# A change to a kernel

A Trainium2 kernel in raw Bass. Each change is traced through the code before it is run; then its result is given, and at the end why.

## The kernel

This version passes the check below. Parts that the changes do not touch are left out, as marked.

~~~python
from contextlib import ExitStack
import concourse.bass as bass
from concourse import mybir
F32 = mybir.dt.float32
I32 = mybir.dt.int32
F16 = mybir.dt.float16
BF16 = mybir.dt.bfloat16
ALU = mybir.AluOpType
ACT = mybir.ActivationFunctionType
AX = mybir.AxisListType
P = 128
CH = 4
# ... lines 13 to 32 left out
def gnn_stack(nc, t, out):
    N = t["x"].shape[0]
    E = t["src"].shape[0]
    H0 = t["L0_gnn_W1"].shape[1] // P
    H1 = t["L1_gnn_W1"].shape[1] // P
# ... lines 38 to 42 left out
    TN = 125
    TP = 2
    PN = TN * TP
    NT = N // TN
    NP = N // PN
# ... lines 48 to 55 left out
    AH = RING * HALF
    AW = AH * W
    TB = 2
    NS = NIT // TB
# ... lines 60 to 63 left out
    assert N % PN == 0 and NP % 2 == 1 and FULL == NG - 1 and 0 < TAIL < HE and TAIL % CW == 0
# ... lines 65 to 67 left out
    with ctx:
# ... lines 69 to 72 left out
        def sems(name, n):
            return [sem(f"{name}{i}") for i in range(n)]
# ... lines 75 to 78 left out
        x1_d = dram("x1_rows", (N, P))
        x2_d = dram("x2_rows", (N, P))
# ... lines 81 to 142 left out
        high_low = wide[:, 0, 0:NQ * P].bitcast(F16).rearrange("p (k q f) -> p k q f", k=2, f=P)
        scale = sb("scale", [P, 2])
        tmax = sb("tmax", [P, SL])
        pow2 = sb("pow2", [1, 2])
        ident = sb("ident", [P, P])
        ones = sb("ones", [P, P])
        fill_i, mark_i = (wide_f[0:1, (15 + n) * 1024:(15 + n) * 1024 + GE].bitcast(I32) for n in range(2))
        missed = sb("missed", [P, NG])
        xb = sb("xb", [TN, 2, TP, P])
        yb = sb("yb", [TN, 2, TP, ROW3])
# ... lines 153 to 158 stand in the diff
        hT_f = hT[:, :, :, :].rearrange("p s m n -> p (s m n)")
        key_1h = [a[:, n * CW * KW // 2:(n + 1) * CW * KW // 2].bitcast(F16).rearrange("p (c k) -> p c k", k=KW)
                  for a in (key_1h, hT_f) for n in range(2)]
        st = sb("st", [TN, 2, TP, 6])
        mv = sb("mv", [TN, 2, TP, 2])
        rstd = sb("rstd", [TN, 2, TP])
        norm_eps = sb("norm_eps", [P, 1])
        w01 = sb("w01", [P, 2, H0 * P])
        w02 = sb("w02", [P, H0, P])
        w11 = sb("w11", [P, H1 * P])
        w12 = sb("w12", [P, H1, P])
        w21 = sb("w21", [P, 2, H1 * P])
        w22 = sb("w22", [P, H1, 2, P])
# ... lines 172 to 177 left out
        col = sb("col", [P, 32])
        b01, b11, g11, e11, b12, g12, e12, b21, gatb = (0, 4, 6, 8, 10, 11, 12, 13, 15)
        eps1 = col[:, 20:21]
        row2 = sb("row2", [1, 4, P])
        ln_gb = sb("ln_gb", [TN, 2, P])
        bn1 = sb("bn1", [P, H1, NP, 6])
        bn2 = sb("bn2", [P, NP, 6])
        bnm = sb("bnm", [P, H1 + 1, 2])
        bns = sb("bns", [P, H1 + 1, 2])
# ... lines 187 to 194 left out
        beg_i = sb("beg_i", [TN, NT], I32)
        end_i = sb("end_i", [TN, NT], I32)
        push = sb("push", [TN, NT, 2 * HEADS])
        psum6 = sb("psum6", [TN, 2, TP, HEADS])
        wloop = sb("wloop", [TN, NT, HEADS])
        ends = sb("ends", [P, 2, 2, 2 * HEADS])
        goes = sb("goes", [2 * HEADS, 2, P])
        carry = sb("carry", [2 * HEADS, 2, P + 1])
        start = sb("start", [P, 16])
        allc = sb("allc", [P, 2])
# ... lines 205 to 211 stand in the diff
        ps_z = [ps[5 + s][0:TN, 0:TP * 2 * P].rearrange("p (t k f) -> p t k f", t=TP, k=2) for s in range(2)]
        ps_a = [ps[4 + i][:, 128:128 + HALF * HEADS * W] for i in range(RING)]
        ps_n = [ps[4 + i][0:NSUM, 0:HALF * W] for i in range(RING)]
        ps_k = [[ps[2 * s + k] for k in range(2)] for s in range(2)]
        ps_d = [ps[s][:, 0:TB * AW] for s in range(2)]
        ps_x = ps[0][:, 0:HEADS * W]
        ps_xn = ps[0][0:1 + EF, 256:256 + W]
        ps_m = ps[7]
        ps_v = [ps[1 + s][0:TN, 0:TP * 2 * HEADS].rearrange("p (t k) -> p t k", t=TP) for s in range(2)]
        ps_l = [[ps[1 + 2 * s + k][0:TN, 0:HEADS * P] for k in range(TP)] for s in range(2)]
# ... lines 222 to 229 left out
        rows_loaded = sems("rows_loaded", RING)
        rows_landed = sems("rows_landed", RING)
# ... lines 232 to 235 left out
        adj_stored = sems("adj_stored", 2)
        slice_in = sems("slice_in", SL)
# ... lines 238 to 251 left out
        ea_landed = sems("ea_landed", RING)
        att_landed = sems("att_landed", RING)
        xe_stored = sems("xe_stored", RING)
        as_stored = sems("as_stored", RING)
# ... lines 256 to 281 left out
        ea_tail = sem("ea_tail")
        node_rc = sem("node_rc")
        node_dve = sem("node_dve")
        node_pe = sem("node_pe")
        dst_ready = sem("dst_ready")
        bn_var = sem("bn_var")
        bn_root = sem("bn_root")
        bn_ready = sem("bn_ready")
        x_iota = sem("x_iota")
        x_wrap = sem("x_wrap")
# ... lines 292 to 297 stand in the diff
        class Stage:
            def __init__(self, name, kinds, loads=0, stores=0):
                def of(kind):
                    return sem(f"{name}_{kind}") if kind in kinds.split() else None
                self.landed0 = list(pair_counts[0])
                self.stored0 = list(pair_counts[1])
                self.stores = stores
                for s in range(2):
                    pair_counts[0][s] += 16 * loads * ((NP + 1 - s) // 2)
                    pair_counts[1][s] += 16 * stores * ((NP + 1 - s) // 2)
                self.T = of("T")
                self.xT = of("xT")
                self.a = of("a")
                self.H = of("H")
                self.h = of("h")
                self.Y = of("Y")
                self.step = of("step")
                self.done = of("done")
            def landed(self, s, u):
                return pair_landed[s], self.landed0[s] + 16 * (u + 1)
            def stored(self, s, n):
                return pair_stored[s], self.stored0[s] + 16 * self.stores * n
        d0 = Stage("d0", "T xT H h Y step done", loads=1, stores=1)
        d1a = Stage("d1a", "T a H h done", loads=1)
        d1b = Stage("d1b", "xT h Y done")
        d1c = Stage("d1c", "xT Y step done", loads=1, stores=1)
        d2a = Stage("d2a", "T xT a H h Y done", loads=1, stores=2)
        d2b = Stage("d2b", "T xT a H h Y step done", loads=1, stores=1)
        d3 = Stage("d3", "T xT a Y step done", loads=1, stores=1)
        L0, C3 = range(2)
        LEAD = 3
        SUMMED = lambda a: a * NG
        ONEHOTS = lambda a: a * (NG + LEAD)
        FREED = lambda a: HALF * (RING + a * NG)
        PIECES = -(-N // 512)
        SCALED = (1, 1, 2)
        def arrived(a, i, u):
# ... lines 335 to 347 stand in the diff
            return a[:, bass.ds(PN * q, PN)]
        def group_of(a, g):
            return a.rearrange("(g h p c) f -> p g h c f", h=HALF, p=P, c=CW)[:, bass.ds(g, 1), :, :, :]
        def slot_of(a):
            return a.rearrange("p (i h c) f -> p i h c f", h=HALF, c=CW)
        def batch_pair(t, s):
            return adj_d[bass.ds(TB * t, TB), :, QS * AW * s:QS * AW * (s + 1)].rearrange("b r w -> r b w")
        KEY_PARTS = ((0, -(-NQ // 2)), (-(-NQ // 2), NQ))
        def slices_in(s, k):
            return 16 * k * (NS + (2 if s == SL - 1 else 1))
# ... lines 358 to 379 left out
        def _(sp):
# ... lines 381 to 401 left out
            def load_tail(i, first_done, done):
                sp.dma_start(packed[i][:, 0:CW, :], ea0[FULL * GE:FULL * GE + HE, :].rearrange("(p c) f -> p c f", c=CW)
                             ).then_inc(first_done, 16)
                if first_done is not done:
                    sp.wait_ge(first_done, 16)
                sp.dma_start(packed[i][0:TAIL_P, CW:CH, :], ea0[E - TAIL:E, :].rearrange("(p c) f -> p c f", c=CW)
                             ).then_inc(done, 16)
# ... lines 409 to 411 left out
            def next_ea(u):
                sp.wait_ge(parts_ready, 5 * u + 2)
                for i in range(RING):
                    if isinstance(u, int) and RING * (u + 1) + i == FULL:
# ... lines 416 to 421 left out
            with sp.Fori(1, NIT - 2) as u:
# ... lines 423 to 439 left out
            def missing_groups(load, last):
                sp.wait_ge(dst_ready, 1)
                sp.reg_load(miss, missing_i[0:1, NG:NG + 1])
                with sp.If(sp.snap(miss, min_val=0, max_val=EP) > 0):
# ... lines 444 to 449 left out
                    with sp.Fori(0, NG - 1) as g:
# ... lines 451 to 469 left out
            def load_rows(s_, a, free=None):
                def body(q, u, s, first):
                    if not first:
                        sp.wait_ge(free or s_.done, q - 1)
                    sp.dma_start(xb[:, s:s + 1, :, :], tiles_of(a, q)).then_inc(pair_landed[s], 16)
                pairs(sp, body)
            def stored(s_):
                for s in range(2):
                    sp.wait_ge(*s_.stored(s, (NP + 1 - s) // 2))
            def load_dense(k, a):
# ... lines 480 to 492 left out
                with sp.Fori(1, NS) as t:
                    for s in range(SL):
                        sp.wait_ge(slice_used, SL * (NS * k + t - 1) + s + 1)
                        load_slice(t, s)
            load_rows(d0, t["x"])
            sp.wait_ge(d0.done, NP)
            stored(d0)
            for n in range(2):
                sp.wait_ge(adj_stored[n], 16 * NIT // 2)
            sp.wait_ge(prep_dve, 9)
            sp.wait_ge(push_zeroed, 16 * 2 * HEADS)
# ... lines 504 to 510 stand in the diff
            load_rows(d1c, x1_d)
            sp.wait_ge(node_rc, 1)
            sp.dma_start(rcnt_d.rearrange("(j p) -> j p", p=TN), rcB[:, :]).then_inc(sums_out, 16)
            sp.wait_ge(sums_out, 32)
            sp.wait_ge(d1c.done, NP)
# ... lines 516 to 522 stand in the diff
            load_rows(d2b, q_d, d2b.h)
            def store_xe(g, i):
                for h in range(HALF):
                    sp.dma_start(group_of(xe_d, g)[:, :, h, :, :], rows[:, i:i + 1, CW * h:CW * (h + 1), 0:P]).then_inc(xe_stored[i], 16)
            for n in range(3):
                sp.wait_ge(d2b.done, NP)
                sp.dma_start(DI[n], dst_d[n:n + EP].rearrange("(p j) -> p j", p=P)).then_inc(scan_in, 16)
            sp.wait_ge(pushed, 16 * NT)
            sp.dma_start(PU, push_d.rearrange("(p j) h -> p (j h)", p=P)).then_inc(scan_in, 16)
            with sp.Fori(0, NIT) as u:
                for i in range(RING):
# ... lines 534 to 548 left out
            with sp.Fori(1, NIT) as u:
# ... lines 550 to 554 left out
            load_rows(d3, t3_d)
        @block.gpsimd
        def _(pool):
            pool.memset(ident[:, :], 0.0).then_inc(consts, 1)
# ... lines 559 to 567 left out
            pool.affine_select(out=ident[:, :], in_=ident[:, :], compare_op=ALU.not_equal, fill=1.0, base=0,
# ... lines 569 to 581 left out
            def stored(s_):
                for s in range(2):
                    pool.wait_ge(*s_.stored(s, (NP + 1 - s) // 2))
            def store_rows(s_, jobs):
                def body(q, u, s, first):
                    pool.wait_ge(s_.done, q + 1)
                    for buf, a, width in jobs:
                        pool.dma_start(tiles_of(a, q, width), buf[:, s:s + 1, :, 0:width]).then_inc(pair_stored[s], 16)
                pairs(pool, body)
                stored(s_)
# ... lines 592 to 596 left out
            def gather_chunk(i, c, table, width, done):
                pool.indirect_dma_start(out=packed[i][:, c, :] if width == P else rows[:, i, c, :], out_offset=None, in_=table,
                                        in_offset=bass.IndirectOffsetOnAxis(ap=idx[:, i, c:c + 1], axis=0)).then_inc(done, 16)
            def gather(table, width):
                with pool.Fori(0, NIT):
# ... lines 602 to 607 left out
            def missing_groups(table, width=P):
                pool.wait_ge(dst_ready, 1)
                pool.reg_load(miss, missing_i[0:1, NG:NG + 1])
                with pool.If(pool.snap(miss, min_val=0, max_val=EP) > 0):
                    with pool.Fori(0, NG) as g:
# ... lines 613 to 629 left out
            def onehots_b(u=None):
                for i in range(RING):
                    if u is None:
# ... lines 633 to 641 left out
            def split(u, s):
                whole = ea[:, :, :, :].rearrange("p i c f -> p (i c) f")
                part = [parts[:, s, :, 1 + EF * n:1 + EF * (n + 1)] for n in range(3)]
                if isinstance(u, int):
# ... lines 646 to 649 left out
                for n in range(3):
# ... lines 651 to 653 left out
                    if not (isinstance(u, int) and u + n == 0):
# ... lines 655 to 660 left out
            with pool.Fori(0, NIT // 2 - 1) as k:
# ... lines 662 to 665 left out
            store_rows(d0, [(yb, x1_d, P)])
            missing_groups(x1_d)
            store_rows(d1c, [(yb, x2_d, P)])
            missing_groups(x2_d)
            store_rows(d2a, [(yb, z_d, P), (zb, q_d, P)])
            missing_groups(z_d)
            pool.wait_ge(push_zeroed, 16 * 2 * HEADS)
            for q in range(NP):
                pool.wait_ge(d2b.done, q + 1)
                pool.dma_start(tiles_of(t3_d, q, ROW3), yb[:, q % 2:q % 2 + 1, :, 0:ROW3]).then_inc(pair_stored[q % 2], 16)
# ... lines 676 to 688 left out
            def store_out(q, u, s, first):
                pool.wait_ge(d3.done, q + 1)
                pool.dma_start(tiles_of(out, q), yb[:, s:s + 1, :, 0:P]).then_inc(pair_stored[s], 16)
            pairs(pool, store_out)
            stored(d3)
        @block.scalar
        def _(act):
# ... lines 696 to 698 left out
            def load_col(at, src, n):
                load(col[:, at:at + n], src.rearrange("(m p) -> p m", p=P))
# ... lines 701 to 704 left out
            with nc.allow_non_contiguous_dma(reason="biases by feature"):
                load(w01[:, :, :], t["L0_gnn_W1"].rearrange("(k p) m -> p k m", p=P))
                load(w02[:, :, :], t["L0_gnn_W2"].rearrange("(k p) m -> p k m", p=P))
                load_col(b01, t["L0_gnn_b1"], H0)
# ... lines 709 to 714 left out
                for at, name, n in ((b11, "L1_gnn_b1", H1), (g11, "L1_gnn_g1", H1), (e11, "L1_gnn_be1", H1),
                                    (b12, "L1_gnn_b2", 1), (g12, "L1_gnn_g2", 1), (e12, "L1_gnn_be2", 1),
                                    (b21, "L2_gnn_b1", H1), (gatb, "L3_gnn_gat_bias", HEADS)):
                    load_col(at, t[name], n)
                load(eps1, t["L1_gnn_eps"].to_broadcast([P, 1]))
                load(w21[:, 0, :], t["L2_gnn_W1_l"])
                load(w21[:, 1, :], t["L2_gnn_W1_r"])
# ... lines 722 to 728 left out
            def copy_batch(u, v, s, first):
                if not first:
                    act.wait_ge(adj_stored[s], 16 * v)
                for n in range(AH):
                    act.wait_ge(key_summed, 4 + AH * u + n + 1)
                    for k, (lo, hi) in enumerate(KEY_PARTS):
                        op = act.activation(part_a[s][:, lo:hi, W * n:W * (n + 1)],
                                            ps_k[n % 2][k][:, 0:(hi - lo) * W].rearrange("p (q w) -> p q w", w=W), ACT.Copy)
# ... lines 737 to 745 left out
            with act.Fori(1, NIT // 2 - 1) as v:
                for n in range(2):
                    copy_batch(2 * v + n, v, n, False)
            for n in range(2):
                copy_batch(NIT - 2 + n, NIT // 2 - 1, n, False)
            for n in range(2):
                act.wait_ge(adj_stored[n], 16 * NIT // 2)
            act.wait_ge(key_ready, NH + HALF)
            load(w3[:, :, :].rearrange("p h c -> p (h c)"), t["L3_gnn_W"])
            load(lin[:, :, :], t["L3_gnn_lin_W"].rearrange("(h p) m -> p h m", p=P))
            for n, name in enumerate(("L3_gnn_att_src", "L3_gnn_att_dst")):
                load(att_b[:, n, :, :].rearrange("p h c -> p (h c)"),
                     t[name].rearrange("h c -> (h c)").unsqueeze(0).to_broadcast([P, HEADS * P]))
# ... lines 759 to 781 stand in the diff
                for s in range(SL):
                    act.wait_ge(slice_in[s], slices_in(s, k) + (32 if s == SL - 1 else 16))
                    act.activation(high_low[:, 0, QS * s:QS * (s + 1), :].rearrange("p q f -> p (q f)"), table[:, s, 0:QS * P],
                                   ACT.Copy, scale=scale[:, 0:1]).then_inc(high_ready, 1)
            high_parts(0)
            def hidden1(q, u, s, first):
                for m in range(H1):
                    act.wait_ge(d1a.H, H1 * q + m + 1)
                    act.activation(blk(wide[:, m, :], q), ps_h[2 * s + m], ACT.Identity,
                                   bias=col[:, b11 + m:b11 + m + 1]).then_inc(d1a.h, 1)
            act.wait_ge(sums_out, 16)
            pairs(act, hidden1)
            def norm1(q, u, s, first):
                if not first:
                    act.wait_ge(d1b.Y, q - 1)
                for m in range(H1):
                    act.activation(hT[:, s, m, :], blk(wide[:, m, :], q), ACT.Relu, bias=bns[:, m, 1:2],
                                   scale=bns[:, m, 0:1]).then_inc(d1b.h, 1)
            act.wait_ge(bn_var, 1)
            act.activation(bns[:, 0:H1, 1], bns[:, 0:H1, 1], ACT.Sqrt, bias=norm_eps[:, :]).then_inc(bn_root, 1)
            act.wait_ge(bn_ready, 1)
            pairs(act, norm1)
            def deviations1(q, s):
                deviations(d1c, s, 7 * q + 6)
            def norm2(q, u, s, first):
                if not first:
                    act.wait_ge(d1c.Y, q - 1)
                act.activation(xT[:, s, :], blk(wide[:, 0, :], q), ACT.Identity, bias=bns[:, H1, 1:2],
                               scale=bns[:, H1, 0:1]).then_inc(d1c.xT, 1)
                if not (first and s == 0):
                    deviations1(q - 1, 1 - s)
            act.wait_ge(bn_var, 2)
            act.activation(bns[:, H1, 1:2], bns[:, H1, 1:2], ACT.Sqrt, bias=norm_eps[:, :]).then_inc(bn_root, 1)
            act.wait_ge(bn_ready, 2)
# ... lines 816 to 822 stand in the diff
                act.wait_ge(d2b.T, q + 1)
                act.activation(xT[:, s, :], ps_t[s], ACT.Copy).then_inc(d2b.xT, 1)
            pairs(act, x3T)
            ea16 = t["edge_attr_16"]
            def load_ea(g, i):
                act.dma_start(slot_of(ea[:, i, :, :]), group_of(ea16[0:FULL * GE, :], g)).then_inc(ea_landed[i], 16)
            def load_ea_tail(i, n):
                act.dma_start(ea[:, i, 0:CW, :], ea16[FULL * GE:FULL * GE + HE, :].rearrange("(p c) k -> p c k", c=CW)
                              ).then_inc(ea_tail, 16)
                act.wait_ge(ea_tail, 16 * n)
# ... lines 833 to 839 left out
            with act.Fori(0, NIT - 2) as u:
# ... lines 841 to 861 left out
            def operands3(q, u, s, first):
                act.wait_ge(d3.T, q + 1)
                if not first:
                    act.wait_ge(d3.Y, q - 1)
                act.activation(xT[:, s, :], ps_t[s], ACT.Copy).then_inc(d3.xT, 1)
                act.activation(aT[:, s, :, :], wide[:, :, bass.ds(PN * q, PN)], ACT.Copy).then_inc(d3.a, 1)
                if not (first and s == 0):
                    deviations3(q - 1, 1 - s)
            pairs(act, operands3)
            deviations3(NP - 1, 0)
        @block.tensor
        def _(pe):
# ... lines 874 to 881 left out
            for n in range(2):
                pe.wait_ge(prep_dve, n + 1)
                for c in range(CW):
                    for j in range(HJ):
                        mm = pe.transpose(ps[2 * n + c][:, HR * j:HR * (j + 1)],
                                          lists_f[n][:, j, :].rearrange("r (p c) -> r c p", c=CW)[:, c, :], ident[0:HR, 0:HR])
# ... lines 888 to 891 left out
            pe.matmul(ps[6][0:1, 0:NG], ones[:, 0:1], missed[:, :], start=True, stop=True).then_inc(prep_pe, 1)
# ... lines 893 to 897 left out
            def sums(a, sums_too=False, weigh=False, adjacency=False):
# ... lines 899 to 936 left out
                with pe.Fori(0, NIT // steps) as k:
# ... lines 938 to 942 left out
            def missing_groups(loaded=False, sums_too=False, weigh=False):
                pe.reg_load(miss, missing_i[0:1, NG:NG + 1])
                with pe.If(pe.snap(miss, min_val=0, max_val=EP) > 0):
                    with pe.Fori(0, NG) as g:
                        pe.reg_load(miss, missing_i[0:1, bass.ds(g, 1)])
                        with pe.If(pe.snap(miss, min_val=0, max_val=GE) > 0):
# ... lines 949 to 954 left out
                            with pe.Fori(0, NK):
# ... lines 956 to 966 left out
            def scale_products():
                pe.wait_ge(table_max, 1)
                pe.transpose(ps_m[0:1, 0:P], tmax[:, 0:1], ident[:, :]).then_inc(scale_pe, 1)
                pe.wait_ge(table_max, 2)
                pe.matmul(ps_m[:, P:P + 2], ones[0:1, 0:P], pow2[:, :], start=True, stop=True).then_inc(scale_pe, 1)
            def dense(k):
# ... lines 973 to 977 left out
                        pe.wait_ge(slice_in[s], slices_in(s, k) + (32 if s == SL - 1 else 16) + 16 * (t + 1))
                        for q in range(QS):
                            for part in range(2):
                                mm = pe.matmul(ps_d[b], high_low[:, part, QS * s + q, :], slices[:, s, :, AW * q:AW * (q + 1)],
                                               start=(s == 0 and q == 0 and part == 0),
                                               stop=(s == SL - 1 and q == QS - 1 and part == 1))
                        mm.then_inc(slice_used, 1)
                for b in range(2):
                    dense_step(b, b, True)
                with pe.Fori(1, NS // 2) as v:
# ... lines 988 to 997 stand in the diff
            pe.wait_ge(w_in, 16 * w_loads.n)
            def layer0(q, u, s, first):
                transpose_rows(d0, q, u, s)
                pe.wait_ge(d0.xT, q + 1)
                for m in range(H0):
                    if not (first and s == 0):
                        pe.wait_ge(d0.h, H0 * (q - 1) + m + 1)
                    pe.matmul(ps_h[m], w01[:, 0, m * P:(m + 1) * P], blk(wide[:, 2, :], q), start=True, stop=False)
                    pe.matmul(ps_h[m], w01[:, 1, m * P:(m + 1) * P], xT[:, s, :], start=False, stop=True).then_inc(d0.H, 1)
                pe.wait_ge(d0.h, H0 * (q + 1))
                if not first:
                    pe.wait_ge(d0.done, q - 1)
                for k in range(TP):
                    for m in range(H0):
                        pe.matmul(ps_y[s][:, k, :], hT[:, s, m, TN * k:TN * (k + 1)], w02[:, m, :], start=(m == 0), stop=False)
                    mm = pe.matmul(ps_y[s][:, k, :], ones[0:1, 0:TN], row2[:, 0, :], start=False, stop=True)
                mm.then_inc(d0.Y, 1)
            pairs(pe, layer0)
            pe.wait_ge(d0.done, NP)
            pe.wait_ge(we_in, 32 + 48)
            for k in range(PIECES):
# ... lines 1019 to 1021 left out
                pe.matmul(ps[1 + k % 2][0:1 + HEADS, 0:at.stop - at.start], to_scores[:, :], nsum[:, at], start=True, stop=True
                          ).then_inc(sums_pe, 1)
            for h in range(HEADS):
                mm = pe.transpose(ps[6][:, h * P:(h + 1) * P], w3[:, h, :], ident[:, :])
            mm.then_inc(prep_pe, 1)
            pe.wait_ge(prep_dve, 7)
            for h in range(HEADS):
                mm = pe.matmul(ps[6][:, h * P:(h + 1) * P], w3T[:, h, :], lin[:, h, :], start=True, stop=True)
            mm.then_inc(prep_pe, 1)
            for h in range(HEADS):
                mm = pe.matmul(ps_m[0:1, 256:256 + P], col[:, gatb + h:gatb + h + 1], lin[:, h, :],
                               start=(h == 0), stop=(h == HEADS - 1))
            mm.then_inc(prep_pe, 1)
            pe.wait_ge(prep_dve, 9)
# ... lines 1036 to 1047 stand in the diff
                if not first:
                    pe.wait_ge(d1b.xT, q - 1)
                for m in range(H1):
                    mm = pe.matmul(ps_b[s], w12[:, m, :], hT[:, s, m, :], start=(m == 0), stop=(m == H1 - 1))
                mm.then_inc(d1b.Y, 1)
            pairs(pe, layer1b)
            def layer1c(q, u, s, first):
                pe.wait_ge(d1c.xT, q + 1)
                if not first:
                    pe.wait_ge(d1c.done, q - 1)
                for k in range(TP):
                    mm = pe.transpose(ps_y[s][:, k, :], xT[:, s, TN * k:TN * (k + 1)], ident[:, :])
                mm.then_inc(d1c.Y, 1)
            pairs(pe, layer1c)
            pe.wait_ge(node_dve, 1)
            pe.matmul(ps_m[0:NT, 0:1], tri[:, :], totB[:, :], start=True, stop=True).then_inc(node_pe, 1)
            pe.wait_ge(node_dve, 2)
            for n, a in enumerate((begB[:, :], endB[:, :], *(meanB[:, h, :] for h in range(HEADS)))):
                mm = pe.transpose(ps_m[0:TN, 64 + n * NT:64 + (n + 1) * NT], a, ident[0:NT, 0:NT])
            mm.then_inc(node_pe, 1)
# ... lines 1068 to 1084 stand in the diff
                    for m in range(H1):
                        pe.matmul(to, hT[:, s, m, TN * k:TN * (k + 1)], w22[:, m, :, :].rearrange("p k f -> p (k f)"),
# ... lines 1087 to 1093 stand in the diff
            missing_groups()
            def mean_rows(q, s):
                pe.wait_ge(d2b.a, q + 1)
                if not (isinstance(q, int) and q < 2):
                    pe.wait_ge(d2b.step, steps2b(q - 2) + 1)
                for k in range(TP):
                    mm = pe.transpose(ps_y[s][:, k, :], aT[:, s, 0, TN * k:TN * (k + 1)], ident[:, :])
                mm.then_inc(d2b.Y, 1)
            def layer2b(q, u, s, first):
                if not (isinstance(q, int) and q == NP - 1):
                    mean_rows(q + 1, 1 - s)
                pe.wait_ge(d2b.h, q + 1)
                for k in range(TP):
                    mm = pe.transpose(ps_t[s][:, TN * k:TN * (k + 1)], yb[:, s, k, 0:P], ident[0:TN, 0:TN])
                mm.then_inc(d2b.T, 1)
                pe.wait_ge(d2b.xT, q + 1)
                if not first:
                    pe.wait_ge(d2b.done, q - 1)
                for k in range(TP):
                    mm = pe.matmul(ps_v[s][:, k, :], xT[:, s, TN * k:TN * (k + 1)], v6[:, :], start=True, stop=True)
                mm.then_inc(d2b.H, 1)
            mean_rows(0, 0)
            pairs(pe, layer2b)
            for k, (n, dirs) in enumerate(SCANS):
                pe.wait_ge(scan_dve, 2 * k + 1)
                for d in range(dirs):
                    pe.transpose(ps_m[0:n, 2 * d * P:(2 * d + 1) * P], ends[:, d, 0, 0:n], ident[:, :])
                    mm = pe.transpose(ps_m[0:n, (2 * d + 1) * P:(2 * d + 2) * P], ends[:, d, 1, 0:n], ident[:, :])
                mm.then_inc(scan_pe, 1)
                pe.wait_ge(scan_dve, 2 * k + 2)
                for d in range(dirs):
                    mm = pe.transpose(ps[6][:, 8 * d:8 * d + n], carry[0:n, d, d:d + P], ident[0:n, 0:n])
# ... lines 1126 to 1128 left out
            def layer3(q, u, s, first):
                transpose_rows(d3, q, u, s)
                pe.wait_ge(d3.xT, q + 1)
# ... lines 1132 to 1134 left out
                for k in range(TP):
                    pe.matmul(ps_l[s][k], xT[:, s, TN * k:TN * (k + 1)], fused3[:, :, :].rearrange("p h f -> p (h f)"),
                              start=True, stop=True)
                    for h in range(HEADS):
                        pe.matmul(ps_y[s][:, k, :], aT[:, s, h, TN * k:TN * (k + 1)], fused3[:, h, :], start=(h == 0), stop=False)
                    mm = pe.matmul(ps_y[s][:, k, :], ones[0:1, 0:TN], row2[:, 3, :], start=False, stop=True)
                mm.then_inc(d3.Y, 1)
            pairs(pe, layer3)
        @block.vector
        def _(v):
# ... lines 1145 to 1169 left out
            for c in range(CW):
                v.tensor_copy(by_chunk(dst_f)[:, :, c], ps[c][:, 0:NH]).then_inc(dve_step, step.up())
# ... lines 1172 to 1175 left out
            for c in range(CW):
                v.tensor_copy(by_chunk(src_f)[:, :, c], ps[2 + c][:, 0:NH]).then_inc(dve_step, step.up())
                v.tensor_copy(by_chunk(src_i[:, 0:NE])[:, :, c], ps[2 + c][:, 0:NH]).then_inc(dve_step, step.up())
# ... lines 1179 to 1200 left out
            v.tensor_copy(missing_i[:, 0:NG], ps[6][0:1, 0:NG]).then_inc(dve_step, step.up())
            v.tensor_reduce(missing_f[:, :], ps[6][0:1, 0:NG], AX.X, ALU.add).then_inc(dve_step, step.up())
            part_e = hT[0:EF, 1, :, :].rearrange("p m n -> p (m n)")[:, 0:HEADS * P]
# ... lines 1204 to 1211 left out
            v.tensor_tensor(we_d[:, :, :], ident[0:EF, 0:EF].unsqueeze(1).to_broadcast([EF, HEADS, EF]),
# ... lines 1213 to 1231 left out
            def sums(a, sums_too=False, weigh=False, adjacency=False):
# ... lines 1233 to 1255 left out
                if sums_too:
                    v.memset(wide[:, 1, :], 0.0).then_inc(dve_step, step.up())
                    for i in range(RING):
                        v.memset(ps[4 + i][:, 0:HALF * W], 0.0).then_inc(ps_zero, 1)
# ... lines 1260 to 1266 left out
                def iteration(u, bases, last):
                    for i in range(RING):
# ... lines 1269 to 1275 left out
                        for h in range(HALF):
                            at = bass.ds(bases[HALF * i + h], W)
                            v.wait_ge(psum_free, FREED(a) + HALF * g + h)
                            if sums_too:
                                acc = wide[:, 1:3, at]
                                part = ps[4 + i][:, 0:2 * P].rearrange("p (k w) -> p k w", w=P)[:, :, W * h:W * (h + 1)]
# ... lines 1282 to 1293 left out
                with v.Fori(0, NIT // 2 - 1) as k:
# ... lines 1295 to 1297 left out
            def missing_groups(loaded=0, sums_too=False, weigh=False):
                v.reg_load(miss, missing_i[0:1, NG:NG + 1])
                with v.If(v.snap(miss, min_val=0, max_val=EP) > 0):
                    with v.Fori(0, NG) as g:
                        v.reg_load(miss, missing_i[0:1, bass.ds(g, 1)])
                        with v.If(v.snap(miss, min_val=0, max_val=GE) > 0):
# ... lines 1304 to 1310 left out
                            with v.Fori(0, NK) as k:
# ... lines 1312 to 1368 left out
            def dense(k):
# ... lines 1370 to 1378 left out
                def add_step(t, b, first):
# ... lines 1380 to 1382 left out
                    for n in range(TB * AH):
                        before = TB * AH * (NS * k + t) + n
                        if not (first and b == 0 and n == 0 and k == 0):
                            v.wait_ge(win_added, before)
# ... lines 1387 to 1391 left out
                with v.Fori(1, NS // 2) as t:
# ... lines 1393 to 1395 left out
            def layer_norm(s_, s, n, r, o, last):
                for k in range(TP):
                    v.bn_stats(st[:, s, k, :], r[:, s, k, :]).then_inc(s_.step, 1)
                v.wait_ge(s_.step, n + 2)
                v.reg_add(norms, norms, 1)
                for k in range(TP):
                    v.bn_aggr(mv[:, s, k, :], st[:, s, k, :]).then_inc(s_.step, 1)
                v.wait_ge(root, v.snap(norms, min_val=1, max_val=1 << 20))
                v.reciprocal(rstd[:, s, :], rstd[:, s, :]).then_inc(s_.step, 1)
                v.wait_ge(s_.step, n + 5)
# ... lines 1406 to 1412 left out
            def layer0(q, u, s, first):
                n = 6 * q
                v.wait_ge(d0.Y, q + 1)
                v.tensor_tensor(rb[:, s, :, :], ps_y[s], xb[:, s, :, :], ALU.add).then_inc(d0.step, 1)
                v.wait_ge(d0.step, n + 1)
                if not first:
                    v.wait_ge(*d0.stored(s, u))
                layer_norm(d0, s, n + 1, rb, yb, d0.done)
            pairs(v, layer0)
            for k in range(PIECES):
                v.wait_ge(sums_pe, k + 1)
                at = slice(512 * k, min(512 * (k + 1), N))
                v.tensor_copy(nsum[0:1 + HEADS, at], ps[1 + k % 2][0:1 + HEADS, 0:at.stop - at.start]).then_inc(node_sums, 1)
# ... lines 1426 to 1437 left out
            v.tensor_copy(w3T[:, :, :], ps[6][:, 0:hw].rearrange("p (h c) -> p h c", c=P)).then_inc(prep_dve, 1)
            v.wait_ge(prep_pe, 7)
            v.tensor_copy(fused3[:, :, :], ps[6][:, 0:hw].rearrange("p (h c) -> p h c", c=P)).then_inc(prep_dve, 1)
# ... lines 1441 to 1449 left out
            def stats1(q):
                v.wait_ge(d1a.h, H1 * (q + 1))
                for m in range(H1):
                    op = v.bn_stats(bn1[:, m, bass.ds(q, 1), :], blk(wide[:, m, :], q))
                op.then_inc(d1a.done, 1)
            def layer1(q, u, s, first):
                v.wait_ge(d1a.T, q + 1)
                if not first:
                    v.wait_ge(d1a.H, H1 * (q - 1))
                v.scalar_tensor_tensor(aT[:, s, 0, :], ps_t[s], eps1, blk(wide[:, 2, :], q), ALU.mult, ALU.add
                                       ).then_inc(d1a.a, 1)
                if not (first and s == 0):
                    stats1(q - 1)
            pairs(v, layer1)
            stats1(NP - 1)
            v.wait_ge(d1a.done, NP)
            def norm(lo, hi, frm, g, e):
# ... lines 1467 to 1473 left out
                v.tensor_tensor(bns[:, lo:hi, 0], bns[:, lo:hi, 0], col[:, g:g + hi - lo], ALU.mult).then_inc(dve_step, step.up())
# ... lines 1475 to 1477 left out
                v.tensor_tensor(bns[:, lo:hi, 1], col[:, e:e + hi - lo], bnm[:, lo:hi, 0], ALU.subtract).then_inc(bn_ready, 1)
            norm(0, H1, [bn1[:, m, :, :].rearrange("p q k -> p (q k)") for m in range(H1)], g11, e11)
            def stats2(q, u, s, first):
                v.wait_ge(d1b.Y, q + 1)
                v.tensor_scalar(blk(wide[:, 0, :], q), ps_b[s], col[:, b12:b12 + 1], None, ALU.add).then_inc(d1b.xT, 1)
                v.wait_ge(d1b.xT, q + 1)
                v.bn_stats(bn2[:, bass.ds(q, 1), :], blk(wide[:, 0, :], q)).then_inc(d1b.done, 1)
            pairs(v, stats2)
            v.wait_ge(d1b.done, NP)
            norm(H1, H1 + 1, [bn2[:, :, :].rearrange("p q k -> p (q k)")], g12, e12)
            def layer1c(q, u, s, first):
                n = 7 * q
                v.wait_ge(d1c.Y, q + 1)
                v.wait_ge(*d1c.landed(s, u))
                v.tensor_tensor(rb[:, s, :, :], ps_y[s], xb[:, s, :, :], ALU.add).then_inc(d1c.step, 1)
                v.wait_ge(d1c.step, n + 1)
                v.scalar_tensor_tensor(ub[:, s, :, :], rb[:, s, :, :], 0.0, xb[:, s, :, :], ALU.max, ALU.add).then_inc(d1c.step, 1)
# ... lines 1495 to 1497 left out
                layer_norm(d1c, s, n + 2, ub, yb, d1c.done)
            pairs(v, layer1c)
# ... lines 1500 to 1519 left out
            v.tensor_copy(beg_i[:, :], ps_m[0:TN, 64:64 + NT])
            v.tensor_copy(end_i[:, :], ps_m[0:TN, 64 + NT:64 + 2 * NT])
            v.tensor_copy(amean[:, :, :], ps_m[0:TN, 64 + 2 * NT:64 + (2 + HEADS) * NT].rearrange("p (h j) -> p j h", h=HEADS)
                          ).then_inc(node_dve, 1)
            v.wait_ge(node_dve, 3)
            table_parts(1)
            dense(1)
            missing_groups()
            v.wait_ge(sums_in, 32)
            def mean(s_, q, s):
# ... lines 1530 to 1544 stand in the diff
            dense(2)
            missing_groups()
            def scores2(q, s):
                n = 8 * q + (6 if isinstance(q, int) and q == NP - 1 else 12)
                v.wait_ge(d2b.H, q + 1)
                pj = push[:, bass.ds(TP * q, TP), :]
                v.tensor_copy(yb[:, s, :, P:P + HEADS], ps_v[s][:, :, 0:HEADS])
                v.tensor_copy(pj[:, :, 0:HEADS], ps_v[s][:, :, HEADS:2 * HEADS])
                v.tensor_tensor(psum6[:, s, :, :], ps_v[s][:, :, 0:HEADS], amean[:, bass.ds(TP * q, TP), :], ALU.add
                                ).then_inc(d2b.step, 1)
# ... lines 1555 to 1557 left out
                v.scalar_tensor_tensor(pj[:, :, HEADS:2 * HEADS], psum6[:, s, :, :], SLOPE, psum6[:, s, :, :],
                                       ALU.mult, ALU.max).then_inc(d2b.done, 1)
            def layer2b(q, u, s, first):
                n = steps2b(q)
                if not (isinstance(q, int) and q == NP - 1):
                    if not (first and s == 0):
                        v.wait_ge(d2b.Y, q)
                    mean(d2b, q + 1, 1 - s)
                v.wait_ge(d2b.Y, q + 1)
                v.wait_ge(*d2b.landed(s, u))
                v.tensor_tensor(rb[:, s, :, :], ps_y[s], xb[:, s, :, :], ALU.add).then_inc(d2b.step, 1)
# ... lines 1569 to 1574 left out
            mean(d2b, 0, 0)
            pairs(v, layer2b)
            scores2(NP - 1, (NP - 1) % 2)
# ... lines 1578 to 1589 left out
            def iterations(lo, hi):
                with v.Fori(lo, hi) as u:
# ... lines 1592 to 1631 left out
            def scan_again(k, values, to, take_max):
                n, dirs = SCANS[k]
                v.wait_ge(scan_pe, 2 * k + 2)
                for d in range(dirs):
                    v.tensor_copy(start[:, 8 * d:8 * d + n], ps[6][:, 8 * d:8 * d + n]).then_inc(dve_step, step.up())
# ... lines 1637 to 1693 left out
            def layer3(q, u, s, first):
                n = STEPS3 * q
                v.wait_ge(d3.Y, q + 1)
                v.tensor_tensor(rb[:, s, :, :], ps_y[s], xb[:, s, :, :], ALU.add).then_inc(d3.step, 1)
# ... lines 1698 to 1705 left out
                layer_norm(d3, s, n, rb, ub, d3.step)
# ... lines 1707 to 1709 left out
                v.tensor_tensor(ub[:, s, :, :], ub[:, s, :, :], gb[0], ALU.mult).then_inc(d3.step, 1)
                v.wait_ge(d3.step, n + 1)
                v.tensor_tensor(ub[:, s, :, :], ub[:, s, :, :], gb[1], ALU.add).then_inc(d3.step, 1)
                v.wait_ge(d3.step, n + 2)
                v.tensor_tensor(ub[:, s, :, :], ub[:, s, :, :], xb[:, s, :, :], ALU.add).then_inc(d3.step, 1)
# ... lines 1715 to 1717 left out
                layer_norm(d3, s, n + 3, ub, yb, d3.done)
            pairs(v, layer3)
# ... lines 1720 to 1742 left out
~~~

## The check

Each version is built for the chip and then run in the instruction-level simulator with its race detector on. The run must end, and the outputs must be finite and agree with the reference within bounds. A version can fail by a data race, a semaphore race, a deadlock, NaN or inf, wrong values, a read of memory that it has not written, or a refusal by the build. The simulator fills memory that was never written with NaN and refuses most reads of bytes that still belong to an earlier tile.

## Change 1, to the kernel above

~~~diff
--- before.py
+++ after.py
@@ -153,6 +153,7 @@
         zb = sb("zb", [TN, 2, TP, P])
         rb = sb("rb", [TN, 2, TP, P])
         ub = sb("ub", [TN, 2, TP, P])
+        xa = ub
         xT = sb("xT", [P, 2, PN])
         aT = sb("aT", [P, 2, 3, PN])
         hT = sb("hT", [P, 2, H0, PN])
@@ -205,7 +206,7 @@
         x_mark = sb("x_mark", [1, 2])
         totB = sb("totB", [NT, 1])
         ps = [ctx.enter_context(nc.psum_tensor(f"ps{i}", [P, 512], F32)) for i in range(8)]
-        ps_t = [ps[0][:, PN * s:PN * s + PN] for s in range(2)]
+        ps_t = [ps[7 * s][:, 0:PN] for s in range(2)]
         ps_h = [ps[1 + m][:, 0:PN] for m in range(4)]
         ps_y = [ps[5 + s][0:TN, 0:TP * P].rearrange("p (t f) -> p t f", t=TP) for s in range(2)]
         ps_b = [ps[5 + s][:, 0:PN] for s in range(2)]
@@ -292,6 +293,7 @@
         scan_exp = sem("scan_exp")
         scan_done = sem("scan_done")
         root = sem("root")
+        xa_landed = sems("xa_landed", 2)
         pair_landed = sems("pair_landed", 2)
         pair_stored = sems("pair_stored", 2)
         pair_counts = [[0, 0], [0, 0]]
@@ -335,13 +337,15 @@
             return rows_loaded[i], 16 * ((NIT if a == C3 else 0) + u + 1)
         def steps2b(q):
             return 0 if isinstance(q, int) and q == 0 else 8 * q - 2
-        def pairs(eng, body):
-            body(0, 0, 0, True)
-            body(1, 0, 1, True)
-            with eng.Fori(1, NP // 2) as u:
+        def pairs(eng, body, peeled=2):
+            for q in range(peeled):
+                body(q, q // 2, q % 2, q < 2)
+            with eng.Fori(peeled // 2, NP // 2) as u:
                 body(2 * u, u, 0, False)
                 body(2 * u + 1, u, 1, False)
             body(NP - 1, NP // 2, 0, False)
+        def is_last(q):
+            return isinstance(q, int) and q == NP - 1
         def tiles_of(a, q, width=P):
             return a.rearrange("(q t p) f -> p q t f", t=TP, p=TN)[:, bass.ds(q, 1), :, 0:width]
         def blk(a, q):
@@ -504,7 +508,7 @@
             load_dense(0, x1_d)
             sp.wait_ge(node_sums, 1 + PIECES)
             sp.dma_start(sums_d, nsum[0:1 + HEADS, 0:N]).then_inc(sums_out, 16)
-            load_rows(d1a, x1_d)
+            load_rows(d1a, x1_d, d1a.T)
             sp.wait_ge(sums_out, 16)
             sp.dma_start(cntB[:, :, :], sums_d.rearrange("k (j p) -> j k p", p=TN)).then_inc(sums_in, 16)
             sp.wait_ge(d1a.done, NP)
@@ -516,7 +520,16 @@
             sp.dma_start(rcnt, rcnt_d.unsqueeze(0).to_broadcast([P, N])).then_inc(sums_in, 16)
             stored(d1c)
             load_dense(1, x2_d)
-            load_rows(d2a, x2_d)
+            def rows_2a(q, u, s, first):
+                if not is_last(q):
+                    if not (first and s == 0):
+                        sp.wait_ge(d2a.T, q)
+                    sp.dma_start(xa[:, 1 - s:2 - s, :, :], tiles_of(x2_d, q + 1)).then_inc(xa_landed[1 - s], 16)
+                if not first:
+                    sp.wait_ge(d2a.done, q - 1)
+                sp.dma_start(xb[:, s:s + 1, :, :], tiles_of(x2_d, q)).then_inc(pair_landed[s], 16)
+            sp.dma_start(xa[:, 0:1, :, :], tiles_of(x2_d, 0)).then_inc(xa_landed[0], 16)
+            pairs(sp, rows_2a)
             sp.wait_ge(d2a.done, NP)
             stored(d2a)
             load_dense(2, z_d)
@@ -759,23 +772,20 @@
             def deviations(s_, s, steps):
                 act.wait_ge(s_.step, steps)
                 act.activation(rstd[:, s, :], mv[:, s, :, 1], ACT.Sqrt, bias=norm_eps[0:TN, :]).then_inc(root, 1)
-            def relu_rows(s_, n_h, bias, use_slot, before=None):
-                def body(q, u, s, first):
-                    act.wait_ge(s_.T, q + 1)
-                    act.activation(xT[:, s, :], ps_t[s], ACT.Copy).then_inc(s_.xT, 1)
-                    if before and not (first and s == 0):
-                        before(q - 1, 1 - s)
-                    if not first:
-                        act.wait_ge(s_.Y, q - 1)
-                    for m in range(n_h):
-                        act.wait_ge(s_.H, n_h * q + m + 1)
-                        act.activation(hT[:, s, m, :], ps_h[2 * s + m if use_slot else m], ACT.Relu,
-                                       bias=col[:, bias + m:bias + m + 1]).then_inc(s_.h, 1)
-                return body
+            def hidden0(q, u, s, first):
+                act.wait_ge(d0.T, q + 1)
+                act.activation(xT[:, s, :], ps_t[s], ACT.Copy).then_inc(d0.xT, 1)
+                if not (first and s == 0):
+                    deviations0(q - 1, 1 - s)
+                if not first:
+                    act.wait_ge(d0.Y, q - 1)
+                for m in range(H0):
+                    act.wait_ge(d0.H, H0 * q + m + 1)
+                    act.activation(hT[:, s, m, :], ps_h[m], ACT.Relu, bias=col[:, b01 + m:b01 + m + 1]).then_inc(d0.h, 1)
             act.wait_ge(w_in, 16 * w_loads.n)
             def deviations0(q, s):
                 deviations(d0, s, 6 * q + 5)
-            pairs(act, relu_rows(d0, H0, b01, False, deviations0))
+            pairs(act, hidden0)
             deviations0(NP - 1, 0)
             def high_parts(k):
                 act.wait_ge(scaled, SCALED[k])
@@ -816,7 +826,22 @@
             pairs(act, norm2)
             deviations1(NP - 1, 0)
             high_parts(1)
-            pairs(act, relu_rows(d2a, H1, b21, True))
+            def x2T(q, s):
+                act.wait_ge(d2a.T, q + 1)
+                if not (isinstance(q, int) and q < 2):
+                    act.wait_ge(d2a.H, H1 * (q - 1))
+                act.activation(xT[:, s, :], ps_t[s], ACT.Copy).then_inc(d2a.xT, 1)
+            def hidden2(q, u, s, first):
+                if not is_last(q):
+                    x2T(q + 1, 1 - s)
+                if not first:
+                    act.wait_ge(d2a.Y, q - 1)
+                for m in range(H1):
+                    act.wait_ge(d2a.H, H1 * q + m + 1)
+                    act.activation(hT[:, s, m, :], ps_h[2 * s + m], ACT.Relu,
+                                   bias=col[:, b21 + m:b21 + m + 1]).then_inc(d2a.h, 1)
+            x2T(0, 0)
+            pairs(act, hidden2)
             high_parts(2)
             def x3T(q, u, s, first):
                 deviations(d2b, s, steps2b(q) + 5)
@@ -988,10 +1013,10 @@
                     for b in range(2):
                         dense_step(2 * v + b, b, False)
                 pe.wait_ge(win_added, TB * AH * NS * (k + 1))
-            def transpose_rows(s_, q, u, s):
-                pe.wait_ge(*s_.landed(s, u))
+            def transpose_rows(s_, q, u, s, buf=xb):
+                pe.wait_ge(*((xa_landed[s], 16 * (u + 1)) if buf is xa else s_.landed(s, u)))
                 for k in range(TP):
-                    mm = pe.transpose(ps_t[s][:, TN * k:TN * (k + 1)], xb[:, s, k, :], ident[0:TN, 0:TN])
+                    mm = pe.transpose(ps_t[s][:, TN * k:TN * (k + 1)], buf[:, s, k, :], ident[0:TN, 0:TN])
                 mm.then_inc(s_.T, 1)
             sums(L0, sums_too=True, adjacency=True)
             missing_groups(loaded=True, sums_too=True)
@@ -1036,12 +1061,14 @@
             dense(0)
             missing_groups()
             def layer1(q, u, s, first):
-                transpose_rows(d1a, q, u, s)
+                if not is_last(q):
+                    transpose_rows(d1a, q + 1, u + s, 1 - s)
                 pe.wait_ge(d1a.a, q + 1)
                 if not first:
                     pe.wait_ge(d1a.h, H1 * (q - 1))
                 for m in range(H1):
                     pe.matmul(ps_h[2 * s + m], w11[:, m * P:(m + 1) * P], aT[:, s, 0, :], start=True, stop=True).then_inc(d1a.H, 1)
+            transpose_rows(d1a, 0, 0, 0)
             pairs(pe, layer1)
             def layer1b(q, u, s, first):
                 pe.wait_ge(d1b.h, H1 * (q + 1))
@@ -1068,17 +1095,9 @@
             pe.wait_ge(node_dve, 3)
             dense(1)
             missing_groups()
-            def layer2(q, u, s, first):
-                transpose_rows(d2a, q, u, s)
-                pe.wait_ge(d2a.xT, q + 1)
-                pe.wait_ge(d2a.a, q + 1)
-                if not first:
-                    pe.wait_ge(d2a.h, H1 * (q - 1))
-                for m in range(H1):
-                    pe.matmul(ps_h[2 * s + m], w21[:, 0, m * P:(m + 1) * P], aT[:, s, 0, :], start=True, stop=False)
-                    pe.matmul(ps_h[2 * s + m], w21[:, 1, m * P:(m + 1) * P], xT[:, s, :], start=False, stop=True).then_inc(d2a.H, 1)
+            def second2(q, s):
                 pe.wait_ge(d2a.h, H1 * (q + 1))
-                if not first:
+                if not (isinstance(q, int) and q < 2):
                     pe.wait_ge(d2a.done, q - 1)
                 for k in range(TP):
                     to = ps_z[s][:, k, :, :].rearrange("p k f -> p (k f)")
@@ -1087,7 +1106,21 @@
                                   start=(m == 0), stop=False)
                     mm = pe.matmul(to, ones[0:1, 0:TN], row2[:, 1:3, :].rearrange("p k f -> p (k f)"), start=False, stop=True)
                 mm.then_inc(d2a.Y, 1)
-            pairs(pe, layer2)
+            def layer2(q, u, s, first):
+                if not is_last(q):
+                    transpose_rows(d2a, q + 1, u + s, 1 - s, xa)
+                pe.wait_ge(d2a.xT, q + 1)
+                pe.wait_ge(d2a.a, q + 1)
+                if not first:
+                    pe.wait_ge(d2a.h, H1 * (q - 1))
+                for m in range(H1):
+                    pe.matmul(ps_h[2 * s + m], w21[:, 0, m * P:(m + 1) * P], aT[:, s, 0, :], start=True, stop=False)
+                    pe.matmul(ps_h[2 * s + m], w21[:, 1, m * P:(m + 1) * P], xT[:, s, :], start=False, stop=True).then_inc(d2a.H, 1)
+                if not (first and s == 0):
+                    second2(q - 1, 1 - s)
+            transpose_rows(d2a, 0, 0, 0, xa)
+            pairs(pe, layer2, 4)
+            second2(NP - 1, (NP - 1) % 2)
             pe.wait_ge(d2a.done, NP)
             scale_products()
             dense(2)
@@ -1530,15 +1563,18 @@
                 v.tensor_tensor(aT[:, s, 0, :], blk(wide[:, 2, :], q), blk(rcnt, q), ALU.mult).then_inc(s_.a, 1)
             def rest2(q, u, s, first):
                 v.wait_ge(d2a.Y, q + 1)
+                v.wait_ge(*d2a.landed(s, u))
                 if not first:
                     v.wait_ge(*d2a.stored(s, u))
                 v.tensor_copy(yb[:, s, :, 0:P], ps_z[s][:, :, 0, :])
                 v.tensor_tensor(zb[:, s, :, :], ps_z[s][:, :, 1, :], xb[:, s, :, :], ALU.add).then_inc(d2a.done, 1)
             def layer2(q, u, s, first):
-                if not first:
-                    v.wait_ge(d2a.H, H1 * (q - 1))
-                mean(d2a, q, s)
+                if not is_last(q):
+                    if not (first and s == 0):
+                        v.wait_ge(d2a.H, H1 * q)
+                    mean(d2a, q + 1, 1 - s)
                 rest2(q, u, s, first)
+            mean(d2a, 0, 0)
             pairs(v, layer2)
             table_parts(2)
             scale_parts()
~~~

### Trace

1. Hunks, in order.
 - `xa = ub`: second name for an SBUF buffer.
 - `ps_t` slot 1 moves from bank 0 columns 250..499 to bank 7 columns 0..249.
 - `xa_landed`: two new semaphores.
 - `pairs` gains `peeled`; `is_last` is new.
 - d1a row loads are freed by `d1a.T`, not `d1a.done`.
 - `rows_2a` loads x2 twice: into `xa` one tile ahead, into `xb` for the residual.
 - `relu_rows` becomes `hidden0` and, for d2a, `x2T`/`hidden2`.
 - `transpose_rows` takes `buf`.
 - PE `layer1` and `layer2` transpose one tile ahead; `second2` lags one tile, with `peeled=4`.
 - Vector `layer2` runs `mean` one tile ahead; `rest2` waits for `xb`.

2. Bank 7 is also `ps_m` and may be one of the `ps[4 + i]` banks of `sums`. Does a transpose of tile 1 meet an older reader there?
 - d0: tile 1 is transposed after tile 0's matmuls, which read `wide[:, 2, :]`. Those need the sums already evacuated; the ordering wait sits in left-out lines, but the matmuls needed it before too.
 - d1a: the gat-bias product in `ps_m` precedes `pe.wait_ge(prep_dve, 9)`.
 - d2a: the node results in `ps_m` are read before `pe.wait_ge(node_dve, 3)`.
 - After d2a: `scale_products` follows `pe.wait_ge(d2a.done, NP)`.
 - Scans: they follow d2b, where PE waited `d2b.xT` for every tile.
 - d3: tile 1 follows tile 0's products of `aT`, copied from `wide`. Lines 1132 to 1134 are left out, so that last link is seen only through the operand.

3. d0 itself: `layer0` still waits `d0.xT, q + 1` before moving on, so each slot is read before the next transpose. `hidden0` keeps the old order: xT, deviations of q-1, Y wait, relu. `n_h` is H0, bias `b01`, PSUM `ps_h[m]`, as the old call passed. The removed function has no other caller printed.

4. d1a, PE. Before the loop: tile 0 into bank 0. `layer1(0)` transposes tile 1 with u+s = 0, slot 1: `landed(1, 0)`. `layer1(1)` does tile 2 with u+s = 1, slot 0: `landed(0, 1)`. At q = 2u the next is u, slot 1; at q = 2u+1 it is u+1, slot 0. The last body skips, and the loop's last odd trip already did NP-1.
 - Overwriting `ps_t[1-s]` needs tile q-1 read by Vector. `layer1(q-1)` waited `d1a.a >= q`, which counts tile q-1.
 - Vector reading tile q while PE writes q+1 now falls in banks 0 and 7. The PSUM page of the Trainium skill makes a same-bank overlap an error even at other columns; the move of slot 1 removes that overlap.

5. d1a, SP. Tile q into `xb[s]` waits `d1a.T >= q-1`, so tile q-2 was transposed. Vector's `layer1` reads `ps_t` and `wide`, not `xb`, so T is a sufficient release. PE's transpose of q+1 at step q needs the load that waits `T >= q`, already raised. The following d1c loads come after `sp.wait_ge(d1a.done, NP)`.

6. `xa` shares bytes with `ub`. Who used `ub` last? Vector in d1c, `layer_norm(d1c, s, n + 2, ub, yb, d1c.done)`. SP passed `d1c.done >= NP` and `stored(d1c)` before the first `xa` load. The next printed writer is Vector itself after `rest2(NP-1)`, which waits Y = NP; all transposes of `xa` precede that on PE. The inside of `layer_norm` and of d2b's norm is partly left out. No other printed use lies between.

7. `xa` slots. Tile 0 into slot 0 gives `xa_landed[0]` 16. Body 0 loads tile 1 in slot 1, unwaited, into a free slot. Body 1 waits `T >= 1`, then tile 2 in slot 0. Body q waits `T >= q`, covering the slot's tile q-1. PE waits `16 * (u + s + 1)`: tile 2 gives 32 on slot 0, right. Can two loads share a semaphore in flight? The DMA page warns of this; `T` of the older tile implies its 16 arrived, so no.

8. `xb` in d2a: tile q waits `d2a.done >= q-1`, so `rest2(q-2)` read the slot. `rest2` now waits `d2a.landed(s, u)`, replacing the order PE used to give. `pair_landed` still gets one load per tile, matching `loads=1`.

9. Shared operands in d2a.
 - `xT[1-s]`: `x2T(q+1)` waits `H1*q` on H, finished tile q-1. The first two tiles skip; d1c's readers of `xT` ended before `deviations1(NP - 1, 0)`.
 - `ps_t[1-s]`: PE's transpose q+1 follows its wait `xT >= q` in step q-1, tile q-1 copied.
 - `aT[1-s]`: `mean(q+1)` waits `H >= H1*q`, same tile.
 - `hT[s]`: `Y >= q-1` means `second2(q-2)` finished.
 - `ps_h`: `h >= H1*(q-1)` covers tile q-2.
 - `ps_z[s]`: `second2(q)` waits `done >= q-1`.

10. Does the lag close a cycle? First trips: PE `layer2(0)` transposes 0 and 1, Scalar makes xT 1, then xT 2 after T = 2; Vector makes a = 1 and 2, then rests on Y = 1. `layer2(1)` needs tile 2 in `xa`: SP body 1 waits T >= 1, and body 0's `xb` load had no wait. It then runs `second2(0)`, giving Y = 1. Vector proceeds.
 Middle q: PE `layer2(q)` needs SP past `done >= q-2`. That is `rest2(q-3)`, which needs Y = q-2 from PE step q-2, earlier. `a >= q+1` comes from Vector step q-1 before its `rest2(q-1)`; reaching it needs Y = q-1 from PE step q-1. Scalar's `hidden2(q-1)` needs T = q+1 from PE step q-1 and Y >= q-2. `second2(q-1)` needs exactly its H1*q relus. Every dependence points backwards.
 Last: step NP-1 runs `second2(NP-2)`, then `second2(NP-1, 0)` is called outside; NP is odd, so slot 0 is right.

11. Peeling four: bodies 0 to 3 have u 0,0,1,1 and `first` only for q < 2. The Fori begins at u = 2, q = 4, whose `second2(3)` waits done >= 2. Other engines peel two with the same tile counts; the Fori bound needs NP of at least 7, and N is not printed. `wide_f` indexing past 15 * 1024 suggests a large N.

12. Legality: transposes read SBUF and write PSUM, Scalar and Vector read it; no new operand is odd. `xa`, `is_last` and `xb` exist before use. SBUF does not grow. Two semaphores are added; the total is not printed.

13. No fault found on the printed lines. The riskiest new access is the early transpose into bank 7 or 0 while the other slot is read; `pe.wait_ge(d1a.a, q + 1)` and `pe.wait_ge(d2a.xT, q + 1)` one step earlier close it. The reuse of `ub` comes next, closed by `sp.wait_ge(d1c.done, NP)`. The remaining doubt is in left-out lines touching `ub` or bank 7. The forecast is a pass.

Verdict before the run: it passes the check (chance of passing: 86 in 100).

### Result

The version passed the check.

## Why change 1 passed

A near version failed with a data race:

~~~text
RaceCondition: Single-core race (core 0)
READ(xb) without proper synchronization with prior op WRITE(xb) that updates pair_landed1 to 768, but this READ only waited on pair_landed1 >= 576. The prior op is SDMA packets on HWDGE queue of SP (qSPDynamicHW) engines 0,1,2,3,4 (#932 on engine 0).
[cut]
~~~

From that version to this one:

~~~diff
--- before.py
+++ after.py
@@ -1564,4 +1564,5 @@
             def rest2(q, u, s, first):
                 v.wait_ge(d2a.Y, q + 1)
+                v.wait_ge(*d2a.landed(s, u))
                 if not first:
                     v.wait_ge(*d2a.stored(s, u))
~~~

The weakest place is the residual read in `rest2`, `xb[:, s, :, :]`. The removed PE `layer2` transposed from `xb` after `s_.landed(s, u)`, so `d2a.Y` carried that wait to Vector. Now PE transposes `xa` under `xa_landed`, and `d2a.Y` carries no wait on `pair_landed`, the semaphore of the second load into `xb`. SP's order does not help the load that the message names, slot 1's last into `xb`: SP issues the last load into `xa` ahead of it.

`v.wait_ge(*d2a.landed(s, u))` restores the order, and it is the only line that differs. Without it the read is reported as having waited only on `pair_landed1 >= 576`. Slot 1 gains 16 per pair in d0, d1a and d1c, so 576 = 3 * 16 * 12 is d1c's last value there, and 768 = 4 * 16 * 12 is d2a's last load. This gives NP = 25. The reading instruction is cut; likely it is the `zb` add, the only printed reader of `xb` in d2a. The deciding rule comes from the message: a read of what an SP load writes needs a wait from which that load's completion follows.

The early transposes hold as well. `d1a.a` and `d2a.xT`, awaited one PE step earlier, release the other `ps_t` slot. `d2a.T` releases `xa`.

The trace in hindsight. The forecast was right. Step 8 decided it: it saw that `d2a.landed` replaces the order PE used to give, and that SP's `done >= q-1` releases the slot. Steps 4, 7, 9 and 10 recount correctly, but for one slip without effect: step 10 credits `layer2(0)` with tile 0's transpose, which stands before the loop. No conclusion of a step is false.

Step 11 left N open and leaned on a guess from `wide_f`; the message's 576 and 768 give NP = 25, so peeling four leaves u from 2 to 11 in the loop. Steps 2 and 6 rested partly on left-out lines, inside d3's wait and `layer_norm`; the pass settles those doubts for the checker, not for the chip.

To carry over. When a consumer's operand is moved to a second copy of the data, check every other reader of the first copy: an order it had through that consumer's semaphore may be gone, and then it needs a wait that covers the load.
